# Feed-forward stage: final residual add of the last row tile moved from GpSimd to VectorE, in two halves

A Trainium2 kernel in raw Bass, reviewed for correctness before it was run.

## The reference

~~~python
import numpy as np
import jax
import jax.numpy as jnp
def _softmax(x, axis=-1):
    return jax.nn.softmax(x, axis=axis)
def _gelu(x):
    return jax.nn.gelu(x, approximate=True)
def _silu(x):
    return jax.nn.silu(x)
def _sigmoid(x):
    return jax.nn.sigmoid(x)
def _layernorm(x, axis=-1, eps=1e-05):
    m = jnp.mean(x, axis=axis, keepdims=True)
    v = jnp.var(x, axis=axis, keepdims=True)
    return (x - m) / jnp.sqrt(v + eps)
def _scatter_add(tgt, idx, src, axis=0):
    return tgt.at[idx].add(src)
def _segment_sum(src, seg, n):
    return jax.ops.segment_sum(src, seg, n)
kernel_name = 'mk_vit_tower_cls_d1_tok_img4096_r4_869221'
def setup_inputs(seed: int=0):
    np.random.seed(seed)
    _w = jnp.asarray
    def _rec_inputs():
        import jax
        import jax.numpy as jnp
        _rk = jax.random.key(seed)
        x = -0.00348982 + 0.707501 * jax.random.normal(jax.random.fold_in(_rk, 1), (32, 128, 64, 2), jnp.float32)
        cls_tok = 0.02 * jax.random.normal(jax.random.fold_in(_rk, 5), (1, 1, 1024), jnp.float32)
        return (x, cls_tok)
    x, cls_tok = _rec_inputs()
    def _L0_tok_setup():
        import jax, jax.numpy as jnp
        import numpy as np
        H, N, S, CH, LEN = (128, 64, 128, 1, 1024)
        def _s4d_kernel(log_dt, C, B, inv_A_real, A_imag, L):
            dt = jnp.exp(log_dt)
            Cc = C[..., 0] + 1j * C[..., 1]
            Bc = B[..., 0] + 1j * B[..., 1]
            A = -jnp.exp(inv_A_real) + 1j * A_imag
            rep = H // A.shape[0]
            A = jnp.tile(A, (rep, 1))
            Bc = jnp.tile(Bc, (rep, 1))
            dtA = A * dt[:, None]
            Cc = Bc[None, :, :] * Cc
            Cc = Cc * (jnp.exp(dtA) - 1.0) / A
            ell = jnp.arange(L, dtype=jnp.float32)
            V = jnp.exp(dtA[:, :, None] * ell)
            K = 2.0 * jnp.einsum('chn,hnl->chl', Cc, V).real
            return K.astype(jnp.float32)
        key = jax.random.key(seed)
        k1, k2 = jax.random.split(key, 2)
        log_dt = jax.random.uniform(k1, (H,), minval=float(np.log(0.001)), maxval=float(np.log(0.1))).astype(jnp.float32)
        inv_A_real = jnp.full((S, N), float(np.log(0.5)), dtype=jnp.float32)
        A_imag = jnp.tile((np.pi * jnp.arange(N, dtype=jnp.float32))[None, :], (S, 1))
        B = jnp.stack([jnp.ones((S, N), jnp.float32), jnp.zeros((S, N), jnp.float32)], axis=-1)
        C = (jax.random.normal(k2, (CH, H, N, 2)) * 0.5 ** 0.5).astype(jnp.float32)
        return {'log_dt': log_dt, 'C': C, 'B': B, 'inv_A_real': inv_A_real, 'A_imag': A_imag, 'L': LEN}
    _L0_tok_all = _L0_tok_setup()
    _L0_tok_in = {k: v for k, v in _L0_tok_all.items() if k in ('log_dt', 'B', 'inv_A_real', 'A_imag')}
    del _L0_tok_all
    def _L0_attn_setup():
        import math
        import jax, jax.numpy as jnp
        import numpy as np
        B, T, E = (2, 512, 1024)
        H, HKV = (32, 8)
        DH = E // H
        G = H // HKV
        ROPE_THETA = 500000.0
        ROPE_FACTOR = 32.0
        HI_FREQ_FACTOR = 4.0
        LO_FREQ_FACTOR = 1.0
        ORIG_CTX = 2048
        def _rope_cos_sin(t_len):
            inv_freq = 1.0 / ROPE_THETA ** (jnp.arange(0, DH, 2, dtype=jnp.float32) / DH)
            wavelen = 2.0 * math.pi / inv_freq
            cut_lo = ORIG_CTX / HI_FREQ_FACTOR
            cut_hi = ORIG_CTX / LO_FREQ_FACTOR
            inv_freq = jnp.where(wavelen > cut_hi, inv_freq / ROPE_FACTOR, inv_freq)
            smooth = (ORIG_CTX / wavelen - LO_FREQ_FACTOR) / (HI_FREQ_FACTOR - LO_FREQ_FACTOR)
            smoothed = (1.0 - smooth) * inv_freq / ROPE_FACTOR + smooth * inv_freq
            is_medium = ~(wavelen < cut_hi) & ~(wavelen > cut_lo)
            inv_freq = jnp.where(is_medium, smoothed, inv_freq)
            pos = jnp.arange(t_len, dtype=jnp.float32)
            freqs = pos[:, None] * inv_freq[None, :]
            emb = jnp.concatenate([freqs, freqs], axis=-1)
            return (jnp.cos(emb), jnp.sin(emb))
        def _rotate_half(x):
            x1, x2 = jnp.split(x, 2, axis=-1)
            return jnp.concatenate([-x2, x1], axis=-1)
        key = jax.random.key(seed)
        kx, kq, kk, kv, ko = jax.random.split(key, 5)
        w = lambda k, shape: jax.random.normal(k, shape, jnp.float32) * 0.02
        return {'x': jax.random.normal(kx, (B, T, E), jnp.float32), 'Wq': w(kq, (E, E)), 'Wk': w(kk, (HKV * DH, E)), 'Wv': w(kv, (HKV * DH, E)), 'Wo': w(ko, (E, E))}
    _L0_attn_all = _L0_attn_setup()
    _L0_attn_in = {k: v for k, v in _L0_attn_all.items() if k in ('Wq', 'Wk', 'Wv', 'Wo')}
    del _L0_attn_all
    def _L0_ffn_setup():
        import jax, jax.numpy as jnp
        import numpy as np
        N_BITS = 8
        QMAX = float(2 ** (N_BITS - 1) - 1)
        QMIN = -QMAX - 1.0
        EPS = 1e-08
        def _fq(x, scale):
            return jnp.clip(jnp.round(x / scale), QMIN, QMAX) * scale
        def fake_quant_per_token(x):
            max_abs = jnp.max(jnp.abs(x), axis=-1, keepdims=True)
            scale = jnp.maximum(max_abs / QMAX, EPS)
            return _fq(x, scale)
        def fake_quant_per_channel(w):
            max_abs = jnp.max(jnp.abs(w), axis=1, keepdims=True)
            scale = jnp.maximum(max_abs / QMAX, EPS)
            return _fq(w, scale)
        key = jax.random.key(seed)
        kx, kw, kb = jax.random.split(key, 3)
        B, S, D_IN, D_OUT = (4, 512, 1024, 1024)
        x = jax.random.normal(kx, (B, S, D_IN), dtype=jnp.float32)
        w = jax.random.normal(kw, (D_OUT, D_IN), dtype=jnp.float32) * 0.02
        b = jax.random.normal(kb, (D_OUT,), dtype=jnp.float32) * 0.02
        return {'x': x, 'w': w, 'b': b}
    _L0_ffn_all = _L0_ffn_setup()
    _L0_ffn_in = {k: v for k, v in _L0_ffn_all.items() if k in ('w', 'b')}
    del _L0_ffn_all
    return {'x': x, 'cls_tok': cls_tok, 'L0_tok_log_dt': _L0_tok_in['log_dt'], 'L0_tok_B': _L0_tok_in['B'], 'L0_tok_inv_A_real': _L0_tok_in['inv_A_real'], 'L0_tok_A_imag': _L0_tok_in['A_imag'], 'L0_attn_Wq': _L0_attn_in['Wq'], 'L0_attn_Wk': _L0_attn_in['Wk'], 'L0_attn_Wv': _L0_attn_in['Wv'], 'L0_attn_Wo': _L0_attn_in['Wo'], 'L0_ffn_w': _L0_ffn_in['w'], 'L0_ffn_b': _L0_ffn_in['b']}
def reference(x, cls_tok, L0_tok_log_dt, L0_tok_B, L0_tok_inv_A_real, L0_tok_A_imag, L0_attn_Wq, L0_attn_Wk, L0_attn_Wv, L0_attn_Wo, L0_ffn_w, L0_ffn_b):
    import jax
    import jax.numpy as jnp
    def _L0_tok_ref(log_dt, C, B, inv_A_real, A_imag, L):
        import jax, jax.numpy as jnp
        import numpy as np
        H, N, S, CH, LEN = (128, 64, 128, 1, 1024)
        def _s4d_kernel(log_dt, C, B, inv_A_real, A_imag, L):
            dt = jnp.exp(log_dt)
            Cc = C[..., 0] + 1j * C[..., 1]
            Bc = B[..., 0] + 1j * B[..., 1]
            A = -jnp.exp(inv_A_real) + 1j * A_imag
            rep = H // A.shape[0]
            A = jnp.tile(A, (rep, 1))
            Bc = jnp.tile(Bc, (rep, 1))
            dtA = A * dt[:, None]
            Cc = Bc[None, :, :] * Cc
            Cc = Cc * (jnp.exp(dtA) - 1.0) / A
            ell = jnp.arange(L, dtype=jnp.float32)
            V = jnp.exp(dtA[:, :, None] * ell)
            K = 2.0 * jnp.einsum('chn,hnl->chl', Cc, V).real
            return K.astype(jnp.float32)
        return _s4d_kernel(log_dt, C, B, inv_A_real, A_imag, L)
    def _L0_attn_ref(x, Wq, Wk, Wv, Wo):
        import math
        import jax, jax.numpy as jnp
        import numpy as np
        B, T, E = (2, 512, 1024)
        H, HKV = (32, 8)
        DH = E // H
        G = H // HKV
        ROPE_THETA = 500000.0
        ROPE_FACTOR = 32.0
        HI_FREQ_FACTOR = 4.0
        LO_FREQ_FACTOR = 1.0
        ORIG_CTX = 2048
        def _rope_cos_sin(t_len):
            inv_freq = 1.0 / ROPE_THETA ** (jnp.arange(0, DH, 2, dtype=jnp.float32) / DH)
            wavelen = 2.0 * math.pi / inv_freq
            cut_lo = ORIG_CTX / HI_FREQ_FACTOR
            cut_hi = ORIG_CTX / LO_FREQ_FACTOR
            inv_freq = jnp.where(wavelen > cut_hi, inv_freq / ROPE_FACTOR, inv_freq)
            smooth = (ORIG_CTX / wavelen - LO_FREQ_FACTOR) / (HI_FREQ_FACTOR - LO_FREQ_FACTOR)
            smoothed = (1.0 - smooth) * inv_freq / ROPE_FACTOR + smooth * inv_freq
            is_medium = ~(wavelen < cut_hi) & ~(wavelen > cut_lo)
            inv_freq = jnp.where(is_medium, smoothed, inv_freq)
            pos = jnp.arange(t_len, dtype=jnp.float32)
            freqs = pos[:, None] * inv_freq[None, :]
            emb = jnp.concatenate([freqs, freqs], axis=-1)
            return (jnp.cos(emb), jnp.sin(emb))
        def _rotate_half(x):
            x1, x2 = jnp.split(x, 2, axis=-1)
            return jnp.concatenate([-x2, x1], axis=-1)
        b, t, _ = x.shape
        q = (x @ Wq.T).reshape(b, t, H, DH).transpose(0, 2, 1, 3)
        k = (x @ Wk.T).reshape(b, t, HKV, DH).transpose(0, 2, 1, 3)
        v = (x @ Wv.T).reshape(b, t, HKV, DH).transpose(0, 2, 1, 3)
        cos, sin = _rope_cos_sin(t)
        cos = cos.astype(x.dtype)[None, None]
        sin = sin.astype(x.dtype)[None, None]
        q = q * cos + _rotate_half(q) * sin
        k = k * cos + _rotate_half(k) * sin
        qg = q.reshape(b, HKV, G, t, DH)
        scores = jnp.einsum('bhgtd,bhkd->bhgtk', qg.astype(jnp.float32), k.astype(jnp.float32)) / math.sqrt(DH)
        causal = jnp.tril(jnp.ones((t, t), dtype=bool))
        scores = jnp.where(causal[None, None, None], scores, jnp.finfo(jnp.float32).min)
        attn = jax.nn.softmax(scores, axis=-1).astype(x.dtype)
        ctx = jnp.einsum('bhgtk,bhkd->bhgtd', attn, v)
        out = ctx.reshape(b, H, t, DH).transpose(0, 2, 1, 3).reshape(b, t, E)
        return out @ Wo.T
    def _L0_ffn_ref(x, w, b):
        import jax, jax.numpy as jnp
        import numpy as np
        N_BITS = 8
        QMAX = float(2 ** (N_BITS - 1) - 1)
        QMIN = -QMAX - 1.0
        EPS = 1e-08
        def _fq(x, scale):
            return jnp.clip(jnp.round(x / scale), QMIN, QMAX) * scale
        def fake_quant_per_token(x):
            max_abs = jnp.max(jnp.abs(x), axis=-1, keepdims=True)
            scale = jnp.maximum(max_abs / QMAX, EPS)
            return _fq(x, scale)
        def fake_quant_per_channel(w):
            max_abs = jnp.max(jnp.abs(w), axis=1, keepdims=True)
            scale = jnp.maximum(max_abs / QMAX, EPS)
            return _fq(w, scale)
        w_q = fake_quant_per_channel(w)
        x_q = fake_quant_per_token(x)
        y = jnp.einsum('bsi,oi->bso', x_q, w_q) + b
        return y
    h = _L0_tok_ref(L0_tok_log_dt, x, L0_tok_B, L0_tok_inv_A_real, L0_tok_A_imag, 1024)
    h = jnp.concatenate([jnp.broadcast_to(cls_tok, (h.shape[0], 1, h.shape[2])), h], axis=1)
    h = h + _L0_attn_ref(_layernorm(h, axis=-1), L0_attn_Wq, L0_attn_Wk, L0_attn_Wv, L0_attn_Wo)
    h = h + _L0_ffn_ref(_layernorm(h, axis=-1), L0_ffn_w, L0_ffn_b)
    return h
_drawn_inputs = setup_inputs
def setup_inputs(seed=0):
    import zlib
    import numpy as np
    out = dict(_drawn_inputs(seed))
    spreads = {'L0_tok_inv_A_real': (-0.6931471824645996, 0.2)}
    factors = {}
    for name, (base, spread) in spreads.items():
        noise = np.random.default_rng([zlib.crc32(name.encode()), seed]).standard_normal(out[name].shape)
        drawn = base * np.exp(spread * noise) if base else spread * noise
        out[name] = jnp.asarray(drawn.astype(out[name].dtype))
    for name, factor in factors.items():
        out[name] = (out[name] * factor).astype(out[name].dtype)
    return out
~~~

## The kernel before

This version passed the check below.

Parts that the change does not touch are left out, as marked.

~~~python
from contextlib import ExitStack
from dataclasses import dataclass
import math
from typing import Any
import numpy as np
import concourse.bass as bass
from concourse import mybir
F32 = mybir.dt.float32
F32R = mybir.dt.float32r
BF16 = mybir.dt.bfloat16
I32 = mybir.dt.int32
ALU = mybir.AluOpType
ACT = mybir.ActivationFunctionType
AX = mybir.AxisListType
P = 128
NB = 32
NH = 128
NS = 64
L = 1024
JB = 8
PB = L // JB
HEADS, HKV, DH = 32, 8, 32
GQ = HEADS // HKV
HALVES = HEADS // 16
EC = L // P
KV = HKV * DH
QKV = L + 2 * KV
NBLK = QKV // 512
BK = 512
MAGIC = 12582912.0
TWO_PI_DOWN = 6.2831845
PI_DOWN = 3.1415925
NEG = -1.0e30
CP, CH = 16, 8
NCP = NH // CP
SLOTS = 2 * JB + 2
C_ID, C_MASK = 0, P
C_CQ = C_MASK + P
C_SQ, C_CK, C_SK = C_CQ + DH, C_CQ + 2 * DH, C_CQ + 3 * DH
C_EQ = C_CQ + 4 * DH
C_EK = C_EQ + 2 * DH
C_KEEP = C_EK + 2 * DH
C_IOTA, C_SWAP, C_QT = 0, PB, PB + P
C_MIX = PB + P + 8
C_ALL = C_KEEP + C_MIX
# ... lines 46 to 83 left out
def exists(tile, count):
    return not fixed(tile) or 0 <= number(tile) < count
def has_rows(tile):
    return not fixed(tile) or -1 <= number(tile) < NB
def last_rows(tile):
    return at(tile, -1)
def at_least(eng, sem, value):
# ... lines 91 to 95 left out
ARENA = 52080
W_BLOCK = 2 * EC * BK
MIX = (
# ... lines 99 to 112 left out
MIX_LOOP = (("yb", 8192, (2, CP, PB), F32), ("ho", 44096, (2, CH, 2 * PB), F32))
WEIGHTS = tuple((f"w_{part}{b}", W_BLOCK * b + EC * BK * i, (EC, BK), F32R)
                for b in range(NBLK) for i, part in enumerate(("hi", "lo")))
RAW = (("cls_sb", 28736, (L,), F32),
       ("raw2", 31808, (4, L), F32), ("raw1", 35904, (4, L), F32), ("raw0", 40000, (4, L), F32))
W_PREP = (("w_raw", 36928, (4, L), F32), ("wq", 50496, (2, L), BF16))
ATTENTION = (
# ... lines 120 to 122 left out
    ("pr", 34880, (4, GQ, P), F32), ("pT", 36928, (HALVES, 4, GQ * P), F32), ("ctxo", 41024, (HALVES, GQ * P), F32),
    ("ra", 42048, (BK,), F32), ("rb", 42560, (BK,), F32), ("rsq", 43072, (BK,), F32), ("rsk", 43584, (KV,), F32),
    ("c_end", 43840, (EC, P), F32), ("q_end", 44864, (L,), F32), ("k_end", 45888, (KV,), F32),
    ("v_end", 46144, (KV,), F32), ("wq8", 46400, (EC, L), BF16))
WO_RAW = (("wo_raw", 0, (EC, L), F32),)
FFN = (
    ("h1", 0, (2, L), F32), ("hb", 2048, (2, L), F32), ("f_xn", 4096, (L,), F32), ("xr", 5120, (L,), F32),
    ("ya", 6144, (2, L), F32), ("wo_hi", 8192, (EC, L), F32R), ("wo_lo", 16384, (EC, L), F32R),
    ("cT_hi", 24576, (2, EC, P), F32R), ("cT_lo", 26624, (2, EC, P), F32R), ("ctx_in", 28736, (2, L), F32),
    ("h_in0", 30784, (L,), F32), ("bias_sb", 32832, (L,), F32),
    ("prod", 34880, (L,), F32), ("ctx_end", 35904, (L,), F32),
    ("yo", 36928, (2, L), F32), ("xq", 38976, (2, L), BF16), ("xqT", 40000, (2, EC, P), BF16),
    ("w_scale", 42048, (L,), F32),
    ("ml_end", 43072, (2, HEADS), F32), ("s_end", 43136, (HEADS,), F32), ("nm_end", 43168, (HEADS,), F32),
    ("e_end", 43200, (2, HEADS), F32), ("w_end", 43264, (2, HEADS), F32), ("h_in1", 50496, (L,), F32))
def overlaid(nc, ctx, *layouts):
    tensors = {}
    for i, layout in enumerate(layouts):
        with ExitStack() as placed:
            end = 0
            for name, first, shape, dtype in layout:
                assert first >= end and first % 8 == 0, name
                if first > end:
                    placed.enter_context(nc.sbuf_tensor(f"gap{i}_{end}", [P, first - end], F32))
                tensors[name] = placed.enter_context(nc.sbuf_tensor(name, [P] + list(shape), dtype))
                end = first + -(-columns(shape, dtype) // 8) * 8
                assert end <= ARENA, name
    ctx.enter_context(nc.sbuf_tensor("arena", [P, ARENA], F32))
    return tensors
def overlaid_banks(nc, ctx, *layouts):
    tensors = {}
    for layout in layouts:
        with ExitStack() as placed:
            for name, shape, dtype in layout:
                tensors[name] = placed.enter_context(nc.psum_tensor(name, [P] + list(shape), dtype))
    ctx.enter_context(nc.psum_tensor("banks", [P, 8, BK], F32))
# ... lines 159 to 179 left out
def mix_stage(nc, ctx, x, log_dt, B, inv_A, A_im, consts, h_dram, sbuf, psum, cst, ident_b, half_c, rows_stored,
              products, rows_out, load_next):
    OUT_BANKS = 4
    S_DECAY, S_TURN = 2 * JB, 2 * JB + 1
    def sem(name):
        return ctx.enter_context(nc.semaphore("mix_" + name))
# ... lines 186 to 224 left out
    XR = NB // 4
    PAIRS = CH // 2
    R_SMALL = 3
    G_TURNS = 2 * JB // 4
    TURNS = [("x", i) for i in range(R_SMALL)] + [("small", 0)] + [("x", i) for i in range(R_SMALL, XR)] + \
            [("swap", i) for i in range(OUT_BANKS)] + [("g", i) for i in range(G_TURNS)] + \
            [("swap", i) for i in range(OUT_BANKS, XR)]
    COPIED = [turn for turn in TURNS if turn[0] != "g"]
# ... lines 233 to 280 left out
    def tensor(pe, between):
# ... lines 282 to 323 left out
        for k in range(NCP):
            pe.wait_ge(powers_ready, k + 1)
            for half in range(2):
                if (k, half) != (0, 0):
                    pe.wait_ge(products, 2 * k + half + 1)
                for i in range(PAIRS):
# ... lines 330 to 333 left out
                    for e in range(2):
                        for jj in range(2):
                            h = 2 * i + e
                            slots = slice(jj * (JB // 2), (jj + 1) * (JB // 2))
                            cols = slice((2 * e + jj) * PB, (2 * e + jj + 1) * PB)
                            for term in (m1, m2):
                                mm = nc.tensor.matmul(bank[:, cols],
                                                      term[:, half, h, slots].rearrange("p j c -> p (j c)"),
                                                      eb[:, k % 3, half * CH + h, :],
# ... lines 343 to 407 left out
    def vector(v):
# ... lines 409 to 413 left out
        V = nc.vector
# ... lines 415 to 493 left out
        def coefficients(k, half):
            at_least(v, rows_ready, unit(k - 1, half, PAIRS))
            hs = slice(k * CP + half * CH, k * CP + (half + 1) * CH)
            for part, (own, term) in enumerate(((c1, m1), (c2, m2))):
                t = V.tensor_tensor(
# ... lines 499 to 527 left out
def attention_stage(nc, ctx, cls, h_dram, ctx_dram, tail_dram, ml_dram, v0_dram, scale_dram, sbuf, psum, small_sb, cst,
                    ident_b, half_c, h_stored, products, rows_out, raw_in, load_wo, load_w, shared):
    XROUNDS = EC * P // BK
    STEPS = HKV
    WHOLE = P + 1
    TAIL = (-1, 1)
    def sem(name):
        return ctx.enter_context(nc.semaphore("att_" + name))
# ... lines 536 to 546 left out
    S_BANK = ps[0:4]
    PT_BANK = ps[4]
    Y_BANK = ps[5]
    PROJ = [ps[6], ps[7]]
# ... lines 551 to 561 left out
    ROUNDS = [("w", i) for i in range(2 * EC)] + [("x", i) for i in range(XROUNDS)] + \
             [("w", i) for i in range(2 * EC, NBLK * EC)]
    R_MIX, R_CLS, R_ALL = EC, 2 * EC, len(ROUNDS)
# ... lines 565 to 605 left out
    def heads_of(g):
        return slice(16 * (g // 4) + g % 4, 16 * (g // 4) + 16, 4)
    def w_unit_at(t, s):
        if at(t, -1):
# ... lines 610 to 644 left out
    def sync(sp, load_first, load_scales):
# ... lines 646 to 652 left out
        def store(b, half):
            sp.wait_ge(ctx_ready, 2 * number(b) + half + 1)
            sp.dma_start(ctx_dram[bass.ds(number(b), 1), :, half * BK:(half + 1) * BK]
                         .rearrange("a t e -> (a t) e"), ctxo[:, half, :]).then_inc(ctx_stored[half], 16)
        def store_ml(b):
# ... lines 658 to 704 left out
    def gpsimd(pool):
        G = nc.gpsimd
# ... lines 707 to 709 left out
        def rope_sum(t, blk):
            cols = KV if blk == 0 else BK
            rows = slice(0, NB if last_rows(t) else P)
            pool.wait_ge(rot_ready, NBLK * nth(t) + blk + 1)
            if last_rows(t):
                dst = k_end[rows] if blk == 0 else q_end[rows, (blk - 1) * BK:blk * BK]
            elif blk == 0:
                at_least(pool, k_turned, number(t))
                dst = rsk[:]
            else:
                at_least(pool, q_turned, 2 * number(t) + blk - 1)
                dst = rsq[:]
            G.tensor_tensor(dst, ra[rows, 0:cols], rb[rows, 0:cols], ALU.add).then_inc(rope_ready, 1)
        def normalise_p(b, g):
            n = STEPS * number(b) + g
# ... lines 725 to 736 left out
        def body(t):
# ... lines 738 to 741 left out
            for s in range(STEPS):
# ... lines 743 to 757 left out
                u = w_unit_at(t, s)
                if u is not None:
                    quantise_w(u)
        pool.wait_ge(cls_var_ready, 1)
# ... lines 762 to 782 left out
    def tensor(pe, turn_wo, project_first):
        PARTS = ((xT_hi, w_hi), (xT_hi, w_lo), (xT_lo, w_hi))
        def project(t, n0, n1):
            for n in range(n0, n1):
# ... lines 787 to 790 left out
                if r == 0:
                    at_least(pe, rot_ready, q - 1)
                    if blk == 2:
                        pe.wait_ge(v_stored, nth(t) + 1)
                    if last_rows(t):
                        done = EC * (blk + 1) + (XROUNDS if blk == 2 else 0)
                        pe.wait_ge(hi_done, done)
                        pe.wait_ge(lo_done, done)
                if blk == 0 and r in (0, EC * 3 // 2):
                    half = r // (EC * 3 // 2)
                    pe.wait_ge(x_hi, 2 * nth(t) + half + 1)
                    pe.wait_ge(x_lo, 2 * nth(t) + half + 1)
                x_part, w_part = PARTS[part]
                tok = 0 if blk == 0 and not last_rows(t) else 1
                mm = nc.tensor.matmul(bank[:], x_part[:, t[1], e, tok:tok + P], w_part[blk][:, e, :],
                                      start=(r == 0), stop=(r == EC * 3 - 1))
# ... lines 807 to 852 left out
        def scores(b, half):
# ... lines 854 to 858 left out
            for q in range(GQ):
                for j in range(4):
                    rows = slice(DH * j, DH * (j + 1))
                    mm = nc.tensor.matmul(S_BANK[j][:, q * P:(q + 1) * P], qT[rows, half, q, :],
                                          kT[rows, b[1], half, :], start=True, stop=True)
# ... lines 864 to 889 left out
        def body(t):
# ... lines 891 to 893 left out
            for s in range(STEPS):
# ... lines 895 to 918 left out
                u = w_turn_at(t, s)
                if u is not None:
                    turn_w(u)
                if has_rows(t):
# ... lines 923 to 945 left out
    def scalar(act, copy_wo, split_first):
# ... lines 947 to 982 left out
        def body(t):
            b, c, n = shifted(t, -1), shifted(t, -2), shifted(t, 1)
            for s in range(STEPS):
# ... lines 986 to 1011 left out
                u = w_turn_at(t, s)
                if u is not None:
                    store_w(u)
                d, g = group_at(t, s, 1)
# ... lines 1016 to 1020 left out
    def vector(v, lower_wo, split_first):
        V = nc.vector
# ... lines 1023 to 1034 left out
        def statistics(n):
            u = nth(n)
            if last_rows(n):
                v.wait_ge(h_end_in, 32)
            else:
                v.wait_ge(h_loaded[n[1]], 16 * (n[0] + 1))
            for q in range(2):
                V.bn_stats(st[:, q, :], hbuf[:, n[1], q * BK:(q + 1) * BK]).then_inc(stats, 1)
            v.wait_ge(stats, 2 * u + 2)
            V.memset(gate[:], 0.0)
# ... lines 1045 to 1047 left out
        def normalise(n):
            u = nth(n)
            v.wait_ge(rstd_ready, u + 1)
            at_least(v, x_turned, 2 * u)
            if last_rows(n):
                v.wait_ge(turned, R_CLS + XROUNDS)
            V.tensor_scalar(xn[:], hbuf[:, n[1], :], mv[:, 0:1], rstd[:], ALU.subtract, ALU.mult
# ... lines 1055 to 1061 left out
        def rotate(t, blk):
            n = NBLK * nth(t) + blk
            heads = HKV if blk == 0 else BK // DH
            cos, sin = (C_CK, C_SK) if blk == 0 else (C_CQ, C_SQ)
            rows = slice(0, P)
            if last_rows(t):
                cos, sin = (C_EK, C_EK + DH) if blk == 0 else (C_EQ, C_EQ + DH)
                rows = slice(0, NB)
            count = rows.stop
            bank = PROJ[(t[1] + blk) % 2][rows, 0:heads * DH].rearrange("p (h d) -> p h d", d=DH)
# ... lines 1072 to 1083 left out
        def store_v(t):
            bank = PROJ[t[1]]
            if last_rows(t):
                V.tensor_copy(v_end[0:NB], bank[0:NB, KV:2 * KV]).then_inc(v_stored, 1)
                return
            if not fixed(t) or number(t) >= 2:
                v.wait_ge(weighed, 2 * (number(t) - 1))
                v.wait_ge(v0_out, 16)
# ... lines 1092 to 1099 left out
        def row_maximum(b, g):
            n = STEPS * number(b) + g
            if g == 0 and (not fixed(b) or number(b) >= 2):
                v.wait_ge(ml_stored[b[1]], 16 * b[0])
            v.wait_ge(masked, n + 1)
# ... lines 1105 to 1123 left out
        def body(t):
            b, n = shifted(t, -1), shifted(t, 1)
            for s in range(STEPS):
# ... lines 1127 to 1150 left out
                u = w_unit_at(t, s)
                if u is not None:
                    round_w(u)
                if s == 7 and has_rows(n):
# ... lines 1155 to 1160 left out
        def cls_statistics():
            v.wait_ge(cls_in, 16)
            for q in range(2):
                V.bn_stats(st[:, q, :], cls_sb[:, q * BK:(q + 1) * BK]).then_inc(cls_stats, 1)
            v.wait_ge(cls_stats, 2)
            V.bn_aggr(mv[:], st[:].rearrange("p a b -> p (a b)")).then_inc(cls_stats, 1)
# ... lines 1167 to 1184 left out
def ffn_stage(nc, ctx, bias, h_dram, ctx_dram, tail_dram, v0_dram, scale_dram, ml_dram, out, sbuf, psum, cst, ident_b, half_c,
              small_sb, wo_in, shared, x_turned, scored, rope_ready, xn_ready):
    NT = NB + 1
    WO_ROUNDS = 2 * EC
    PER_HALF = 3 * EC
    def sem(name):
        return ctx.enter_context(nc.semaphore("ffn_" + name))
    wo_raw, wo_hi, wo_lo, wq8 = sbuf["wo_raw"], sbuf["wo_hi"], sbuf["wo_lo"], sbuf["wq8"]
    w_scale, bias_sb, ctx_in = sbuf["w_scale"], sbuf["bias_sb"], sbuf["ctx_in"]
    h_in = [sbuf["h_in0"], sbuf["h_in1"]]
    cT_hi, cT_lo, h1, hb, xn, xr = sbuf["cT_hi"], sbuf["cT_lo"], sbuf["h1"], sbuf["hb"], sbuf["f_xn"], sbuf["xr"]
    ya, yo, xq, xqT = sbuf["ya"], sbuf["yo"], sbuf["xq"], sbuf["xqT"]
    prod, ctx_end, c_end = sbuf["prod"], sbuf["ctx_end"], sbuf["c_end"]
    q_end, k_end, v_end = sbuf["q_end"], sbuf["k_end"], sbuf["v_end"]
# ... lines 1199 to 1201 left out
    C_BANK = [psum["ffn_c0"], psum["ffn_c1"]]
    Y_BANK = [psum["ffn_y0"], psum["ffn_y1"]]
    O_BANK = [psum["ffn_o0"], psum["ffn_o1"]]
# ... lines 1205 to 1221 left out
    rstd_ready = sem("rstd_ready")
    normed = sem("normed")
    max_ready = sem("max_ready")
    scale_ready = sem("scale_ready")
# ... lines 1226 to 1230 left out
    dense = sem("dense")
    scaled = sem("scaled")
    biased = sem("biased")
    out_ready = sem("out_ready")
    out_stored = [sem(f"out_stored{i}") for i in range(2)]
    c_end_turned = sem("c_end_turned")
    end_link = sem("end_link")
# ... lines 1238 to 1243 left out
    v0_out = shared["v0_out"]
    def last_rows(t):
        return at(t, NB)
    def turned_ctx(n, r):
        return C_BANK[r][:] if last_rows(n) else ctx_in[:, n[1], r * BK:(r + 1) * BK]
    def iterations(eng, body):
        body((0, 0))
# ... lines 1251 to 1260 left out
    def load_ctx(sp, n):
        if not fixed(n) or number(n) >= 2:
            sp.wait_ge(c_lo, 2 * number(n) - 2)
        if not last_rows(n):
            for half in range(2):
                sp.wait_ge(ctx_stored[half], 16 * (number(n) + 1))
        src = tail_dram if last_rows(n) else ctx_dram[bass.ds(number(n), 1)].rearrange("a t e -> (a t) e")
        sp.dma_start(ctx_in[:, n[1], :], src).then_inc(ctx_loaded[n[1]], 16)
    def load_h(sp, n):
        if not fixed(n) or number(n) >= 2:
            sp.wait_ge(resid, 2 * number(n) - 2)
        sp.dma_start(h_in[n[1]][:], h_dram[bass.ds(number(n), 1)].rearrange("a t e -> (a t) e")
# ... lines 1273 to 1280 left out
        sp.wait_ge(rope_ready, NBLK * (NB + 1))
        sp.wait_ge(scales_out, 16)
        sp.dma_start(w_scale[:], scale_dram.to_broadcast([P, L])).then_inc(scales_in, 16)
        sp.wait_ge(scored, 2 * NB)
        sp.dma_start(bias_sb[:], bias.rearrange("(a o) -> a o", a=1).to_broadcast([P, L])).then_inc(bias_in, 16)
    def sync(sp):
        def store(c):
            sp.wait_ge(out_ready, number(c) + 1)
            if last_rows(c):
                for p in range(2):
                    sp.wait_ge(out_stored[p], 16 * NB // 2)
                sp.dma_start(out[:, P, :], yo[0:NB, c[1], :]).then_inc(out_stored[c[1]], 16)
                sp.dma_start(out[:, 0, :], yo[NB:2 * NB, c[1], :]).then_inc(out_stored[c[1]], 16)
            else:
                sp.dma_start(out[bass.ds(number(c), 1), 1:P + 1, :].rearrange("a t e -> (a t) e"),
                             yo[:, c[1], :]).then_inc(out_stored[c[1]], 16)
        def body(t):
            if exists(shifted(t, 2), NT):
                load_ctx(sp, shifted(t, 2))
            if exists(shifted(t, 1), NT) and not at(t, 0):
                load_h(sp, shifted(t, 1))
            if exists(shifted(t, -2), NT):
                store(shifted(t, -2))
            if at(t, 2):
                sp.wait_ge(v0_out, 16)
                for q in range(GQ):
                    sp.dma_start(tail_dram[NB:P].rearrange("t (g q d) -> t g q d", g=HKV, q=GQ)[:, :, q, :],
                                 v0_dram.rearrange("o (g d) -> o g d", g=HKV).to_broadcast([P - NB, HKV, DH])
                                 ).then_inc(rest_out, 16)
            if at(t, 3):
                sp.wait_ge(end_ready, 1)
                sp.dma_start(tail_dram[0:NB], ctx_end[0:NB]).then_inc(rest_out, 16)
                sp.wait_ge(rest_out, 16 * (3 + GQ))
        for i in range(2):
            sp.wait_ge(ml_stored[i], 16 * NB // 2)
        sp.dma_start(ml_end[0:NB].rearrange("p s h -> p (s h)"), ml_dram).then_inc(ml_in, 16)
        iterations(sp, body)
        for p in range(2):
            sp.wait_ge(out_stored[p], 16 * ((NT + 1 - p) // 2 + (p == NB % 2)))
    def gpsimd(pool):
        def body(t):
            u = number(t)
            if exists(t, NT):
                pool.wait_ge(var_ready, u + 1)
                nc.gpsimd.tensor_tensor(rstd[:], ve[:], half_c[:], ALU.pow).then_inc(rstd_ready, 1)
                if not fixed(t) or u >= 2:
                    pool.wait_ge(out_ready, u - 1)
                if at(t, 0):
                    pool.wait_ge(bias_in, 16)
                nc.gpsimd.tensor_tensor(hb[:, t[1], :], h1[:, t[1], :], bias_sb[:], ALU.add).then_inc(biased, 1)
            c = shifted(t, -1)
            if exists(c, NT):
                pool.wait_ge(biased, number(c) + 1)
                pool.wait_ge(scaled, 2 * number(c) + 2)
                at_least(pool, out_stored[c[1]], 16 * c[0])
                nc.gpsimd.tensor_tensor(yo[:, c[1], :], ya[:, c[1], :], hb[:, c[1], :], ALU.add).then_inc(out_ready, 1)
        pool.wait_ge(weighed, 2 * NB)
        iterations(pool, body)
    PARTS = ((cT_hi, wo_hi), (cT_hi, wo_lo), (cT_lo, wo_hi))
    def project(pe, t, n0, n1):
        u = number(t)
        for n in range(n0, n1):
            half, r = divmod(n, PER_HALF)
            e, part = divmod(r, 3)
            if n == 0:
                pe.wait_ge(c_hi, 2 * u + 2)
                pe.wait_ge(c_lo, 2 * u + 2)
            if r == 0:
                at_least(pe, resid, 2 * u + half - 1)
            c_part, w_part = PARTS[part]
            mm = nc.tensor.matmul(O_BANK[half][:], c_part[:, t[1], e, :], w_part[:, e, half * BK:(half + 1) * BK],
                                  start=(r == 0), stop=(r == PER_HALF - 1))
            if r == PER_HALF - 1:
                mm.then_inc(out_proj, 1)
    def turn_wo(pe, r):
        b, f = divmod(r, EC)
        if f == 0:
            pe.wait_ge(wo_in[b], 16)
        if r >= 2:
            pe.wait_ge(wo_hi_done, r - 1)
            pe.wait_ge(wo_lo_done, r - 1)
        for q in range(4):
            mm = nc.tensor.transpose(O_BANK[r % 2][:, q * P:(q + 1) * P],
                                     wo_raw[:, 4 * b + q, f * P:(f + 1) * P], ident)
        mm.then_inc(wo_turned, 1)
    def project_first(pe, s):
        if s == 1:
            pe.wait_ge(wo_hi_done, WO_ROUNDS)
            pe.wait_ge(wo_lo_done, WO_ROUNDS)
        per_step = -(-2 * PER_HALF // 7)
        project(pe, (0, 0), (s - 1) * per_step, min(s * per_step, 2 * PER_HALF))
    def copy_wo(act, r):
        b, f = divmod(r, EC)
        act.wait_ge(wo_turned, r + 1)
        nc.scalar.copy(wo_hi[:, f, b * BK:(b + 1) * BK], O_BANK[r % 2][:]).then_inc(wo_hi_done, 1)
    def lower_wo(v, r):
        b, f = divmod(r, EC)
        v.wait_ge(wo_hi_done, r + 1)
        nc.vector.tensor_tensor(wo_lo[:, f, b * BK:(b + 1) * BK], O_BANK[r % 2][:],
                                wo_hi[:, f, b * BK:(b + 1) * BK].bitcast(F32), ALU.subtract).then_inc(wo_lo_done, 1)
    def upper_ctx(act, n):
        if not fixed(n) or number(n) >= 2:
            act.wait_ge(out_proj, 2 * number(n) - 2)
        if not last_rows(n):
            act.wait_ge(ctx_loaded[n[1]], 16 * (n[0] + 1))
        for r in range(2):
            if last_rows(n):
                act.wait_ge(c_turned, r + 1)
            nc.scalar.copy(cT_hi[:, n[1], 4 * r:4 * r + 4, :].rearrange("p c k -> p (c k)"),
# ... lines 1390 to 1400 left out
    def tensor(pe):
# ... lines 1402 to 1419 left out
        def dense_layer(c, half):
            u = number(c)
            if half == 0:
                pe.wait_ge(xq_stored, u + 1)
            at_least(pe, scaled, 2 * u + half - 1)
            for e in range(EC):
                mm = nc.tensor.matmul(Y_BANK[half][:], xqT[:, c[1], e, :], wq8[:, e, half * BK:(half + 1) * BK],
                                      start=(e == 0), stop=(e == EC - 1))
            mm.then_inc(dense, 1)
        def body(t):
            c, n = shifted(t, -1), shifted(t, 1)
            if exists(t, NT) and not at(t, 0):
                project(pe, t, 0, PER_HALF)
            if exists(c, NT) and not at(t, 1):
                turn_xq(c)
            if exists(t, NT) and not at(t, 0):
                project(pe, t, PER_HALF, 2 * PER_HALF)
            if at(t, 1):
                turn_xq(c)
            if last_rows(n):
                turn_last_rows(n, 0)
                turn_last_rows(n, 1)
            if exists(c, NT):
                dense_layer(c, 0)
                dense_layer(c, 1)
# ... lines 1445 to 1449 left out
    def scalar(act):
        def body(t):
            c, n = shifted(t, -1), shifted(t, 1)
            if exists(n, NT) and not last_rows(n):
                upper_ctx(act, n)
            if exists(c, NT):
                act.wait_ge(xq_turned, number(c) + 1)
                nc.scalar.copy(xqT[:, c[1], :, :].rearrange("p c k -> p (c k)"), psb[:]).then_inc(xq_stored, 1)
            if last_rows(n):
                upper_ctx(act, n)
            if at(t, 1):
                act.wait_ge(end_args, 1)
                nc.scalar.activation(e_end[0:NB], w_end[0:NB], ACT.Exp).then_inc(end_exp, 1)
        iterations(act, body)
    def vector(v):
        V = nc.vector
        def residual(t, half):
            u = number(t)
            cols = slice(half * BK, (half + 1) * BK)
            if half == 0:
                v.wait_ge(h_loaded[t[1]], 16 * (t[0] + 1))
                at_least(v, biased, u - 1)
            v.wait_ge(out_proj, 2 * u + half + 1)
            V.tensor_tensor(h1[:, t[1], cols], O_BANK[half][:], h_in[t[1]][:, cols], ALU.add).then_inc(resid, 1)
            v.wait_ge(resid, 2 * u + half + 1)
            V.bn_stats(st[:, half, :], h1[:, t[1], cols]).then_inc(stats, 1)
        def variance(t):
            u = number(t)
            v.wait_ge(stats, 2 * u + 2)
            V.memset(gate[:], 0.0)
            V.bn_aggr(mv[:], st[:].rearrange("p a b -> p (a b)")).then_inc(aggr, 1)
            v.wait_ge(aggr, u + 1)
            V.tensor_scalar(ve[:], mv[:, 1:2], 1e-5, None, ALU.add).then_inc(var_ready, 1)
        def quantise(t):
            u = number(t)
            v.wait_ge(rstd_ready, u + 1)
            V.tensor_scalar(xn[:], h1[:, t[1], :], mv[:, 0:1], rstd[:], ALU.subtract, ALU.mult).then_inc(normed, 1)
            v.wait_ge(normed, u + 1)
            V.tensor_reduce(xm[:], xn[:], AX.X, ALU.max, apply_absolute_value=True).then_inc(max_ready, 1)
            v.wait_ge(max_ready, u + 1)
            V.tensor_scalar(xs[:, t[1], :], xm[:], 1.0 / 127.0, 1e-8, ALU.mult, ALU.max).then_inc(scale_ready, 1)
            v.wait_ge(scale_ready, u + 1)
            V.reciprocal(xi[:], xs[:, t[1], :]).then_inc(inverse_ready, 1)
            v.wait_ge(inverse_ready, u + 1)
            V.tensor_scalar(xr[:], xn[:], xi[:], MAGIC, ALU.mult, ALU.add).then_inc(rounded, 1)
            v.wait_ge(rounded, u + 1)
            if at(t, 0):
                v.wait_ge(weighed, 2 * NB)
            at_least(v, xq_turned, u - 1)
            V.tensor_scalar(xq[:, t[1], :], xr[:], -MAGIC, None, ALU.add).then_inc(xq_ready, 1)
        def scale_out(c, half):
            u = number(c)
            cols = slice(half * BK, (half + 1) * BK)
            if at(c, 0) and half == 0:
                v.wait_ge(scales_in, 16)
            v.wait_ge(dense, 2 * u + half + 1)
            at_least(v, out_ready, u - 1)
            V.scalar_tensor_tensor(ya[:, c[1], cols], Y_BANK[half][:], xs[:, c[1], :], w_scale[:, cols],
                                   ALU.mult, ALU.mult).then_inc(scaled, 1)
        R = slice(0, NB)
        linked = [0]
        def link(ins):
            linked[0] += 1
            ins.then_inc(end_link, 1)
            v.wait_ge(end_link, linked[0])
        def end_scores():
            v.wait_ge(p_turned, 8 * NB)
            link(V.tensor_tensor(prod[R].rearrange("p (a q r) -> p a q r", a=HALVES, q=GQ),
                                 q_end[R].rearrange("p (a q r) -> p a q r", a=HALVES, q=GQ),
                                 k_end[R].rearrange("p (a r) -> p a r", a=HALVES).unsqueeze(2)
                                 .to_broadcast([NB, HALVES, GQ, P]), ALU.mult))
            link(V.tensor_reduce(s_end[R], prod[R].rearrange("p (h d) -> p h d", d=DH), AX.X, ALU.add))
            v.wait_ge(ml_in, 16)
            link(V.scalar_tensor_tensor(nm_end[R], s_end[R], -1.0, ml_end[R, 0], ALU.mult, ALU.min))
            V.tensor_tensor(w_end[R, 0], nm_end[R], ml_end[R, 0], ALU.subtract)
            V.tensor_tensor(w_end[R, 1], nm_end[R], s_end[R], ALU.add).then_inc(end_args, 1)
        def end_weights():
            v.wait_ge(end_exp, 1)
            link(V.tensor_tensor(e_end[R, 0], e_end[R, 0], ml_end[R, 1], ALU.mult))
            link(V.tensor_tensor(s_end[R], e_end[R, 0], e_end[R, 1], ALU.add))
            link(V.reciprocal(s_end[R], s_end[R]))
            link(V.tensor_tensor(w_end[R], e_end[R], s_end[R].unsqueeze(1).to_broadcast([NB, 2, HEADS]), ALU.mult))
            for a in range(HALVES):
                heads = slice(16 * a, 16 * a + 16)
                t = V.tensor_tensor(
                    prod[R, a * BK:(a + 1) * BK].rearrange("p (j q d) -> p j q d", q=GQ, j=4),
                    v_end[R, a * P:(a + 1) * P].rearrange("p (j d) -> p j d", j=4).unsqueeze(2)
                    .to_broadcast([NB, 4, GQ, DH]),
                    w_end[R, 1, heads].rearrange("p (q j) -> p j q", q=GQ).unsqueeze(3)
                    .to_broadcast([NB, 4, GQ, DH]), ALU.mult)
            link(t)
        def end_context():
            v.wait_ge(c_end_turned, 1)
            for a in range(HALVES):
                heads = slice(16 * a, 16 * a + 16)
                t = V.tensor_tensor(
                    ctx_end[R, a * BK:(a + 1) * BK].rearrange("p (j q d) -> p j q d", q=GQ, j=4),
                    C_BANK[a][R].rearrange("p (j q d) -> p j q d", q=GQ, j=4),
                    w_end[R, 0, heads].rearrange("p (q j) -> p j q", q=GQ).unsqueeze(3)
                    .to_broadcast([NB, 4, GQ, DH]), ALU.mult)
            link(t)
            V.tensor_tensor(ctx_end[R], ctx_end[R], prod[R], ALU.add).then_inc(end_ready, 1)
        def body(t):
            c, n = shifted(t, -1), shifted(t, 1)
            if exists(t, NT):
                residual(t, 0)
            if exists(n, NT) and not last_rows(n):
                lower_ctx(v, n, 0)
                lower_ctx(v, n, 1)
            if exists(t, NT):
                residual(t, 1)
                variance(t)
            if last_rows(n):
                lower_ctx(v, n, 0)
                lower_ctx(v, n, 1)
            if exists(t, NT):
                quantise(t)
            if exists(c, NT):
                scale_out(c, 0)
                scale_out(c, 1)
            if at(t, 1):
                end_scores()
            if at(t, 2):
                end_weights()
            if at(t, 3):
                end_context()
        v.wait_ge(v_stored, NB + 1)
        iterations(v, body)
    return Engines(sync, gpsimd, tensor, scalar, vector), load_first, load_scales, turn_wo, project_first, copy_wo, lower_wo, \
        upper_first, lower_first
def program(nc, x, cls_tok, log_dt, B, inv_A, A_im, Wq, Wk, Wv, Wo, w, bias, consts, out):
    h_dram = nc.dram_tensor("h_rows", (NB + 1, P, L), F32, kind="Internal").ap()
    ctx_dram = nc.dram_tensor("ctx_turned", (NB, P, L), F32, kind="Internal").ap()
    tail_dram = nc.dram_tensor("ctx_last_rows", (P, L), F32, kind="Internal").ap()
    ml_dram = nc.dram_tensor("softmax_last_rows", (NB, 2 * HEADS), F32, kind="Internal").ap()
    v0_dram = nc.dram_tensor("cls_value", (1, KV), F32, kind="Internal").ap()
    scale_dram = nc.dram_tensor("w_scales", (1, L), F32, kind="Internal").ap()
    with ExitStack() as ctx:
        sbuf = overlaid(nc, ctx, MIX, MIX_LOOP, WEIGHTS, RAW, W_PREP, ATTENTION, WO_RAW, FFN)
        psum = overlaid_banks(
            nc, ctx,
            [(f"mix_ps{i}", (BK,), F32) for i in range(4)] + [("mix_g", (2, JB, NH), F32)],
            [(f"att_ps{i}", (BK,), F32) for i in range(8)],
            [("ffn_c0", (BK,), F32), ("ffn_c1", (BK,), F32), ("ffn_y0", (BK,), F32), ("ffn_y1", (BK,), F32),
             ("ffn_xq", (2 * BK,), BF16), ("ffn_gap", (BK,), F32), ("ffn_o0", (BK,), F32), ("ffn_o1", (BK,), F32)])
        def sb(name, shape, dt=F32):
            return ctx.enter_context(nc.sbuf_tensor(name, [P] + list(shape), dt))
        def sem(name):
            return ctx.enter_context(nc.semaphore(name))
        cst = sb("cst", (C_KEEP,))
        ident_b = sb("ident_b", (P,), BF16)
        half_c = sb("half_c", (1,))
        att_small = (sb("ml", (2, 2, HEADS)), sb("ri", (2, GQ)), sb("st", (2, 6)), sb("mv", (2,)), sb("ve", (1,)),
                     sb("rstd", (1,)), sb("gate", (1,)), sb("wmax", (EC,)), sb("wsc", (EC,)), sb("winv", (EC,)))
        ffn_small = (sb("ffn_st", (2, 6)), sb("ffn_mv", (2,)), sb("ffn_ve", (1,)), sb("ffn_rstd", (1,)),
                     sb("ffn_gate", (1,)), sb("xm", (1,)), sb("xs", (2, 1)), sb("xi", (1,)))
        raw_in = [sem(f"raw_in{i}") for i in range(NBLK)]
        wo_in = [sem(f"wo_in{i}") for i in range(2)]
        h_stored = [sem(f"h_stored{i}") for i in range(2)]
        products = sem("mix_products")
        rows_out = sem("mix_rows_out")
        shared = {name: sem(name) for name in ("v_stored", "rope_ready", "masked", "p_turned", "p_stored", "weighed",
                                               "ctx_saved", "rest_out", "scales_out", "v0_out")}
        shared["ctx_stored"] = [sem(f"ctx_stored{i}") for i in range(2)]
        shared["ml_stored"] = [sem(f"ml_stored{i}") for i in range(2)]
        def load_qkv(sp):
            raw0 = sbuf["raw0"]
            sp.dma_start(raw0[:, 0:2, :], Wk.rearrange("(t p) e -> p t e", p=P)).then_inc(raw_in[0], 16)
            sp.dma_start(raw0[:, 2:4, :], Wv.rearrange("(t p) e -> p t e", p=P)).then_inc(raw_in[0], 16)
            for b in range(1, NBLK):
                for j in range(4):
                    sp.dma_start(sbuf[f"raw{b}"][DH * j:DH * (j + 1)],
                                 Wq[(b - 1) * BK + j * P:(b - 1) * BK + (j + 1) * P, :]
                                 .rearrange("(q d) e -> d q e", d=DH)).then_inc(raw_in[b], 16)
        def load_wo(sp):
            for b in range(2):
                sp.dma_start(sbuf["wo_raw"][:, 4 * b:4 * b + 4, :],
                             Wo[b * BK:(b + 1) * BK, :].rearrange("(t p) f -> p t f", p=P)).then_inc(wo_in[b], 16)
        def load_w(sp, rows, i):
            return sp.dma_start(rows, w[2 * i * P:2 * (i + 1) * P, :].rearrange("(t p) i -> p t i", p=P))
# ... lines 1630 to 1663 left out
_INS = ['x', 'cls_tok', 'L0_tok_log_dt', 'L0_tok_B', 'L0_tok_inv_A_real', 'L0_tok_A_imag', 'L0_attn_Wq',
        'L0_attn_Wk', 'L0_attn_Wv', 'L0_attn_Wo', 'L0_ffn_w', 'L0_ffn_b']
def kernel(**inputs):
# ... lines 1667 to 1670 left out
    for name in _INS:
        a = np.ascontiguousarray(inputs[name])
        arrays[f"in_{name}_dram"] = a
        args.append(nc.dram_tensor(f"in_{name}_dram", a.shape, mybir.dt.from_np(a.dtype), kind="ExternalInput").ap())
    arrays["in_shape_constants_dram"] = shape_constants()
    args.append(nc.dram_tensor("in_shape_constants_dram", (P, C_ALL), F32, kind="ExternalInput").ap())
    args.append(nc.dram_tensor("out_0_dram", (NB, P + 1, L), F32, kind="ExternalOutput").ap())
# ... lines 1678 to 1680 left out
~~~

## The change

The last tile of the feed-forward stage (tile 32, the left-over rows) has no later tile to overlap with, so its final add `ya + hb` sits on the kernel's tail. The change gives that add to VectorE and splits it into two 512-column halves, each following its own `scale_out` half. GpSimd skips its output add for that tile. It also holds back its bias add until VectorE has normalised the tile, so the shared SBUF interface is free for the critical path.

~~~diff
--- before.py
+++ after.py
@@ -1326,11 +1326,13 @@
                 if not fixed(t) or u >= 2:
                     pool.wait_ge(out_ready, u - 1)
                 if at(t, 0):
                     pool.wait_ge(bias_in, 16)
+                if last_rows(t):
+                    pool.wait_ge(normed, u + 1)
                 nc.gpsimd.tensor_tensor(hb[:, t[1], :], h1[:, t[1], :], bias_sb[:], ALU.add).then_inc(biased, 1)
             c = shifted(t, -1)
-            if exists(c, NT):
+            if exists(c, NT) and not last_rows(c):
                 pool.wait_ge(biased, number(c) + 1)
                 pool.wait_ge(scaled, 2 * number(c) + 2)
                 at_least(pool, out_stored[c[1]], 16 * c[0])
                 nc.gpsimd.tensor_tensor(yo[:, c[1], :], ya[:, c[1], :], hb[:, c[1], :], ALU.add).then_inc(out_ready, 1)
@@ -1505,8 +1507,17 @@
             v.wait_ge(dense, 2 * u + half + 1)
             at_least(v, out_ready, u - 1)
             V.scalar_tensor_tensor(ya[:, c[1], cols], Y_BANK[half][:], xs[:, c[1], :], w_scale[:, cols],
                                    ALU.mult, ALU.mult).then_inc(scaled, 1)
+        def add_last(c, half):
+            u = number(c)
+            cols = slice(half * BK, (half + 1) * BK)
+            v.wait_ge(biased, u + 1)
+            v.wait_ge(scaled, 2 * u + half + 1)
+            v.wait_ge(out_stored[c[1]], 16 * c[0])
+            done = V.tensor_tensor(yo[:, c[1], cols], ya[:, c[1], cols], hb[:, c[1], cols], ALU.add)
+            if half == 1:
+                done.then_inc(out_ready, 1)
         R = slice(0, NB)
         linked = [0]
         def link(ins):
             linked[0] += 1
@@ -1563,11 +1574,13 @@
                 lower_ctx(v, n, 0)
                 lower_ctx(v, n, 1)
             if exists(t, NT):
                 quantise(t)
-            if exists(c, NT):
-                scale_out(c, 0)
-                scale_out(c, 1)
+            for half in range(2):
+                if exists(c, NT):
+                    scale_out(c, half)
+                if last_rows(c):
+                    add_last(c, half)
             if at(t, 1):
                 end_scores()
             if at(t, 2):
                 end_weights()
~~~

## The check

The check is the build for the chip, then a run in the instruction-level simulator with its race detector on. The run must end, and the outputs must be finite and agree with the reference within bounds. The ways it can end:

A. it passes
B. a data race: two accesses to the same memory (SBUF, PSUM or DRAM) that nothing orders, a PSUM bank conflict among them
C. a semaphore race: a wait that different increments can meet, or an increment or clear that is not ordered with a wait and can change what the wait sees
D. deadlock or hang: instructions wait on each other for ever, whether the build finds the cycle, the simulator stops, or the run times out
E. NaN or inf turns up in an output or on the way
F. wrong values: finite, but they differ from the reference by more than the check allows
G. a read of memory that was never written or still holds another tile's data, or an access out of bounds
H. the build refuses the kernel: no space, an operand or instruction that the hardware rules do not allow, or a check of the builder such as low-precision accumulation
I. the chip stops the program with an error

## The review, before the run

The tiles are 0..32. Tile 32 is `(16, 0)` and `last_rows` holds only for that fixed tile, so the loop trips are unchanged.

**`out_ready`, the most doubtful place.** Before the change GpSimd alone raised it, once per tile in order, so "≥ n+1" meant that tile n was in `yo`. Now GpSimd raises it for tiles 0..31 and VectorE raises it once, in `add_last(32, 1)` by `done.then_inc(out_ready, 1)`. SP waits `sp.wait_ge(out_ready, number(c) + 1)`, which is 32 for tile 31 and 33 for tile 32. The wait for 32 means "tile 31 is done" only if VectorE's increment comes after GpSimd's 32nd.

What VectorE waits for before that increment:
- `at_least(v, out_ready, u - 1)` in `scale_out(32, ·)` asks for 31, which is tile 30.
- `v.wait_ge(biased, u + 1)` asks for 33. In GpSimd's trip t=32 the bias add of tile 32 is issued before the output add of tile 31, so this does not cover that output add.
- `v.wait_ge(out_stored[c[1]], 16 * c[0])` asks for 256 on parity 0. That is the store of tile 30, while tile 31 has parity 1.
- `dense` 65 and 66 come from PE. PE needs `xq_stored` 33 and `scaled` 63 or 64, and VectorE itself produces `scaled`.

None of these passes through GpSimd's output add of tile 31. That add starts once `scaled` reaches 64 and `out_stored[1]` reaches 240, then runs in parallel with VectorE's tail. If it is late, `out_ready` goes from 31 to 32 by VectorE's increment. SP could then store `yo[:, 1, :]` while GpSimd is still writing it.

Ordinary timing hides this. The GpSimd add takes about 1024 × 2.6 / 1.2 GHz ≈ 2.2 µs. VectorE must first wait for tile 32's dense matmuls and then run four half-width instructions. That is a margin and not an order, so a detector that works on ordering should object. A wait for `out_ready ≥ u` (32) before the VectorE increment would close it.

**Other waits on `out_ready`.** GpSimd's wait for 31 at t=32 precedes the bias add that VectorE waits on. VectorE's waits for 31 precede its own increment. The store of tile 30 (wait for 31) precedes the `out_stored[0] ≥ 256` that VectorE needs. The wait for 33 needs every increment. Only the wait for 32 is ambiguous.

**`normed` wait on GpSimd.** `pool.wait_ge(normed, u + 1)` asks for 33. VectorE's `normed` for tile 32 needs `rstd_ready` 33, which GpSimd raises just before this wait. VectorE's later work in that trip needs `out_ready` 30 and PE counts, not `biased` 33, so there is no cycle.

**Final counts.** `out_ready` reaches 32 + 1 = 33. `biased` reaches 33 and `scaled` reaches 66. Both last stores still see `out_ready` ≥ 33, and SP's final waits on `out_stored` (18 × 16 and 16 × 16) are unchanged.

**`yo[:, 0, :]`.** GpSimd's write of tile 30 is covered by `out_ready` 31, and its DMA read by `out_stored[0]` 256. Safe.

**`hb[:, 0, :]` and `ya[:, 0, :]`.** `biased` 33 and `scaled` 65/66 cover the reads. `scale_out(32, 1)` writes the other 512 columns. Safe.

**First half without its own increment.** The second half waits for `scaled` 66, raised by a later instruction on the same in-order engine. The kernel already uses this form in `end_context`.

**Operands and numerics.** All operands are F32 SBUF tensors over 128 partitions with matching 512-column slices. It is the same fp32 add with no PSUM access, so the values should not change.

Chances: A 0.12, B 0.08, C 0.75, D 0.02, E 0.005, F 0.01, G 0.005, H 0.005, I 0.005.
Forecast: C

## The result

The version failed with a semaphore race.

~~~text
SemaphoreRace: DVE (I-8290) increments semaphore 222:ffn_out_ready from 32 to 33 and is not ordered after SP (I-462)'s wait for it >= 32, which can be met by Pool (I-1134) (incremented it to 32) and also by this update: on hardware the wait may pass after either.
~~~

## The repair

A later version passed the same check. Against the failing version:

~~~diff
--- before.py
+++ after.py
@@ -1226,18 +1226,19 @@
     inverse_ready = sem("inverse_ready")
     rounded = sem("rounded")
     xq_ready = sem("xq_ready")
     xq_turned = sem("xq_turned")
     xq_stored = sem("xq_stored")
     dense = sem("dense")
     scaled = sem("scaled")
     biased = sem("biased")
     out_ready = sem("out_ready")
+    last_ready = sem("last_ready")
     out_stored = [sem(f"out_stored{i}") for i in range(2)]
     c_end_turned = sem("c_end_turned")
     end_link = sem("end_link")
     end_args = sem("end_args")
     end_exp = sem("end_exp")
     end_ready = sem("end_ready")
     weighed, masked, p_stored, p_turned = shared["weighed"], shared["masked"], shared["p_stored"], shared["p_turned"]
     ctx_stored, ctx_saved, ml_stored = shared["ctx_stored"], shared["ctx_saved"], shared["ml_stored"]
     rest_out, scales_out, v_stored = shared["rest_out"], shared["scales_out"], shared["v_stored"]
@@ -1279,25 +1280,26 @@
             load_h(sp, t)
     def load_scales(sp):
         sp.wait_ge(rope_ready, NBLK * (NB + 1))
         sp.wait_ge(scales_out, 16)
         sp.dma_start(w_scale[:], scale_dram.to_broadcast([P, L])).then_inc(scales_in, 16)
         sp.wait_ge(scored, 2 * NB)
         sp.dma_start(bias_sb[:], bias.rearrange("(a o) -> a o", a=1).to_broadcast([P, L])).then_inc(bias_in, 16)
     def sync(sp):
         def store(c):
-            sp.wait_ge(out_ready, number(c) + 1)
             if last_rows(c):
+                sp.wait_ge(last_ready, 1)
                 for p in range(2):
                     sp.wait_ge(out_stored[p], 16 * NB // 2)
                 sp.dma_start(out[:, P, :], yo[0:NB, c[1], :]).then_inc(out_stored[c[1]], 16)
                 sp.dma_start(out[:, 0, :], yo[NB:2 * NB, c[1], :]).then_inc(out_stored[c[1]], 16)
             else:
+                sp.wait_ge(out_ready, number(c) + 1)
                 sp.dma_start(out[bass.ds(number(c), 1), 1:P + 1, :].rearrange("a t e -> (a t) e"),
                              yo[:, c[1], :]).then_inc(out_stored[c[1]], 16)
         def body(t):
             if exists(shifted(t, 2), NT):
                 load_ctx(sp, shifted(t, 2))
             if exists(shifted(t, 1), NT) and not at(t, 0):
                 load_h(sp, shifted(t, 1))
             if exists(shifted(t, -2), NT):
                 store(shifted(t, -2))
@@ -1510,19 +1512,19 @@
                                    ALU.mult, ALU.mult).then_inc(scaled, 1)
         def add_last(c, half):
             u = number(c)
             cols = slice(half * BK, (half + 1) * BK)
             v.wait_ge(biased, u + 1)
             v.wait_ge(scaled, 2 * u + half + 1)
             v.wait_ge(out_stored[c[1]], 16 * c[0])
             done = V.tensor_tensor(yo[:, c[1], cols], ya[:, c[1], cols], hb[:, c[1], cols], ALU.add)
             if half == 1:
-                done.then_inc(out_ready, 1)
+                done.then_inc(last_ready, 1)
         R = slice(0, NB)
         linked = [0]
         def link(ins):
             linked[0] += 1
             ins.then_inc(end_link, 1)
             v.wait_ge(end_link, linked[0])
         def end_scores():
             v.wait_ge(p_turned, 8 * NB)
             link(V.tensor_tensor(prod[R].rearrange("p (a q r) -> p a q r", a=HALVES, q=GQ),
~~~

## Which parts matter

Each of these was run through the same check:

- only the part of the repair at lines 1235 to 1235 (from `out_stored = [sem(f"out_stored{i}") for i in range(2)]`) of the failing version: failed with a semaphore race, as before
- only the part of the repair at lines 1295 to 1295 (from `sp.dma_start(out[bass.ds(number(c), 1), 1:P + 1, :].rearrange("a t e -`) of the failing version: failed with a semaphore race, as before
- the repair without its part at lines 1288 to 1290 (from `sp.wait_ge(out_ready, number(c) + 1)`) of the failing version: deadlocked ("DeadlockException: Deadlock detected! / simulate(): machine quiescent with 5 timeline(s) still parked — deadlock: /   core 0 I-473: parked on SemWait { wait: SyncWait { sync_type: semaphore, id: 222, ant_name: Some("ffn_out_ready"), wait_mode: sem_ge_imm, wait_value: Some(33), wait_reg: None }, receive_overhead_ns: 0 }")
- the repair without its part at lines 1295 to 1295 (from `sp.dma_start(out[bass.ds(number(c), 1), 1:P + 1, :].rearrange("a t e -`) of the failing version: read memory that it had not written, or went out of bounds ("RuntimeError: Attempt to read data for sbuf tensor yo (id: 104) accessed memory that's potentially conflicting with /   - pT (line 147, ")
- the repair without its part at lines 1519 to 1519 (from `done.then_inc(out_ready, 1)`) of the failing version: failed with a semaphore race, as before

## Why

**The fault.** The change gives `out_ready` a second producer. GpSimd raises it for tiles 0 to 31, now guarded by `if exists(c, NT) and not last_rows(c):`. VectorE raises it once for tile 32, through `done.then_inc(out_ready, 1)` in `add_last`. SP still reads it as a count of finished tiles: `sp.wait_ge(out_ready, number(c) + 1)`, which is 32 for tile 31 and 33 for tile 32.

The value 32 means "tile 31 is in `yo`" only if VectorE's increment cannot come before GpSimd's 32nd. VectorE waits for these things first:

- `at_least(v, out_ready, u - 1)` asks for 31, which covers tile 30.
- `v.wait_ge(biased, u + 1)` asks for 33. GpSimd issues tile 32's bias add before tile 31's output add in the same trip, so this stops one instruction short.
- `v.wait_ge(out_stored[c[1]], 16 * c[0])` asks for 256 on parity 0, the store of tile 30. SP issues that store before its wait for 32.
- `dense` and `scaled` come from TensorE and from VectorE itself.

None of these leads through GpSimd's add of tile 31 or through SP's wait for 32. From 31, the step to 32 can therefore be either engine's. In the simulated run GpSimd made it and VectorE went "from 32 to 33". The tool objects that SP's wait could also have been met by VectorE's update. That update is the only VectorE increment of this semaphore.

**The repair.** VectorE's increment moves to a new semaphore `last_ready`. SP waits `sp.wait_ge(last_ready, 1)` for the last rows and keeps the `out_ready` wait for the other tiles. `out_ready` then has one in-order producer, and 32 again needs all 32 GpSimd adds. This cures the order; it does not merely silence the check.

The partial runs sort the lines:

- **`done.then_inc(last_ready, 1)`** is the part that removes the race. Without it the same race returns.
- **The `last_ready` wait in the last-rows branch** is its other half. Without it SP's wait for 33 stays ahead of the branch, while the only producer left is GpSimd, whose last increment is tile 31's and reaches 32. SP, reaching its last store, waits for an increment that no engine makes. The deadlock message shows `wait_value: Some(33)`.
- **The `out_ready` wait in the `else` branch** keeps the guard on ordinary stores once the shared wait is gone. Without it a store reads `yo` too early. The tool names `pT`, which begins at the same arena offset, 36928. On its own this line leaves the race.
- **The definition of `last_ready`** changes nothing alone, since the race stays. The new wait and the new increment need the name.

The rest of the change needed no repair: the `normed` wait on GpSimd, the split into halves and the moved add all remain in the passing version.

**Not settled.** No run shows VectorE's increment coming first. A different cure, a VectorE wait for `out_ready` ≥ 32 before its increment, is not run. It would order the two increments, but the message complains of an update not ordered after SP's wait, so it is unknown whether the checker would accept it.

## On a chip

It could do harm: if GpSimd's add of tile 31 finished after VectorE's increment, SP could start storing `yo[:, 1, :]` while it was still being written, and tile 31's rows in `out` could be wrong without any error. This rests on the code, on the tool's "on hardware the wait may pass after either", and on the Trainium skill ("Trainium Architecture — The Big Picture"), which says that the engines run in parallel and synchronise only through semaphores. No chip run is shown, and in the simulated order GpSimd came first.

## The review in hindsight

The review named the fault, the semaphore, the wait for 32 and the letter. The deciding step was to list the waits that VectorE passes shortly before its increment and ask whether any leads through GpSimd's add of tile 31. The entry on `biased` did most of the work: "the bias add of tile 32 is issued before the output add of tile 31, so this does not cover that output add". Without reading the order inside GpSimd's trip, `biased` ≥ 33 looks like proof that tile 31 is finished.

It also kept timing and order apart. It estimated the time of GpSimd's add, listed what VectorE still had to do, and then wrote "That is a margin and not an order". The result agrees, since GpSimd did come first in the run and the checker still objected.

One sentence claims more than was checked: "A wait for `out_ready ≥ u` (32) before the VectorE increment would close it". That wait would close the memory hazard, but it was not run. The tool's wording asks about order against SP's wait, and the repair that passed used a separate semaphore.

## What to carry to other kernels

When a change moves the last step of a sequence to another engine, look at every wait on the counting semaphore that step raises. A wait for n, short of the final total, means "step n is done" only while one in-order producer makes the increments, or while something orders the producers. Here a separate semaphore for the new producer passed the check. Its increment, its wait and the old wait for the other tiles had to change together: leaving out one of the three gave a race, a deadlock or a premature read.
